# A change to a kernel

A Trainium2 kernel in raw Bass. Each change is traced through the code before it is run; then its result is given, and at the end why.

## The inputs

From the reference program:

~~~python
kernel_name = 'mk_gps_d1_gnn_r8_78e2d6'
~~~

The reference program's inputs, by name, type and shape:

~~~text
x: float32 [2500, 256]
src: int32 [42500]
dst: int32 [42500]
L0_gnn_W0: float32 [512, 256]
L0_gnn_b0: float32 [256]
L0_gnn_W1: float32 [512, 256]
L0_gnn_b1: float32 [256]
L0_gnn_W2: float32 [512, 256]
L0_gnn_b2: float32 [256]
L0_gnn_Wf: float32 [1024, 256]
L0_gnn_bf: float32 [256]
L0_mix_w_qkv: float32 [256, 768]
L0_mix_b_qkv: float32 [768]
L0_mix_kln_g: float32 [32]
L0_mix_kln_b: float32 [32]
L0_mix_vln_g: float32 [32]
L0_mix_vln_b: float32 [32]
L0_mix_w1: float32 [256, 256]
L0_mix_b1: float32 [256]
L0_mix_w2: float32 [256, 256]
L0_mix_b2: float32 [256]
L0_ffn_Wr: float32 [256, 8]
L0_ffn_br: float32 [8]
L0_ffn_ln_g: float32 [8, 256]
L0_ffn_ln_b: float32 [8, 256]
L0_ffn_W1: float32 [8, 256, 1024]
L0_ffn_b1: float32 [8, 1024]
L0_ffn_W2: float32 [8, 1024, 256]
L0_ffn_b2: float32 [8, 256]
~~~

## The kernel

This version passes the check below. Parts that the changes do not touch are left out, as marked.

~~~python
import contextlib
import numpy as np
import concourse.bass as bass
from concourse import mybir
ALU = mybir.AluOpType
ACT = mybir.ActivationFunctionType
AX_X = mybir.AxisListType.X
F32, F16 = mybir.dt.float32, mybir.dt.float16
I32, U32 = mybir.dt.int32, mybir.dt.uint32
P = 128
N = 2500
D = 256
KD = D // P
NT = (N + P - 1) // P
NP = NT * P
LAST = N - (NT - 1) * P
NC = NP // 512
# ... lines 18 to 37 left out
NE = 8
# ... lines 39 to 45 left out
WS = 64.0
AT_B = NT * NP * 2
HALF = KD * NP * 2
def split_memory(mem):
    def view(off, dims, dt):
        size = 4 if dt in (F32, I32, U32) else 2
        n = int(np.prod(dims))
        v = mem[:, off // 2:(off + n * size) // 2]
        if dt != F16:
            v = v.bitcast(dt)
        if len(dims) == 2:
            v = v.rearrange("p (a b) -> p a b", b=dims[1])
        elif len(dims) == 3:
            v = v.rearrange("p (a b c) -> p a b c", b=dims[1], c=dims[2])
        elif len(dims) == 4:
            v = v.rearrange("p (a b c d) -> p a b c d", b=dims[1], c=dims[2], d=dims[3])
        return v
    return view
def build(nc, I, out):
    ctx = contextlib.ExitStack()
    with ctx:
# ... lines 67 to 69 left out
        view = split_memory(mem)
        ps = ctx.enter_context(nc.psum_tensor("ps", [P, 8, 512], F32))
        names = {}
        def S(name):
            if name not in names:
                names[name] = ctx.enter_context(nc.semaphore(name))
            return names[name]
# ... lines 77 to 80 left out
        ht_hi = view(AT_B, [KD, NP], F16)
        ht_lo = view(AT_B + HALF, [KD, NP], F16)
# ... lines 83 to 87 left out
        ACC_B = AT_B + 4 * HALF
        acc = view(ACC_B, [NT, D], F32)
        WR_B = ACC_B + NT * D * 4
# ... lines 91 to 94 left out
        wf3_hi = view(WR_B + 18432, [KD, D], F16)
        wf3_lo = view(WR_B + 19456, [KD, D], F16)
# ... lines 97 to 107 left out
        C_B = RC_B + 15360
# ... lines 109 to 113 left out
        ident = view(C_B, [P], F32)
        ones = view(C_B + 512, [P], F32)
# ... lines 116 to 118 left out
        mv = view(C_B + 2112, [NT, 2], F32)
        rstd = view(C_B + 2304, [NT], F32)
# ... lines 121 to 136 left out
        std = view(C_B + 2640, [NT], F32)
# ... lines 138 to 165 left out
        iota_c, before, before16 = temp([NC], F32), temp([NC], F32), temp([NC], F16)
# ... lines 167 to 210 left out
        logit, mx = small([NT, NE]), small([NT, NE])
# ... lines 212 to 217 left out
        place_hot = [view(WR_B + 20480 + 2048 * i, [TQ // 2, P, 2], F16) for i in range(2)]
# ... lines 219 to 226 left out
        rs, var2, rstd2, log_b = small([NT]), small([NT]), small([NT]), small([NE])
# ... lines 228 to 235 left out
        w_slot, y_free, found, unused = small([NB]), small([NB]), small([NB]), small([NB])
        assert rt[0] <= R_B + 4096, rt[0]
        assert NB_MAIN % 2 == 0
# ... lines 239 to 245 stand in the diff
        h_hi, h_lo = view(WR_B + 11264, [2, KH, P], F16), view(WR_B + 15360, [2, KH, P], F16)
        x_in, y_out = view(WR_B + 19456, [2, D], F32), view(WR_B + 21504, [2, D], F32)
        w1_now = view(WR_B + 23552, [2, 2, KD, H], F16)
        assert WR_B + 23552 + 16384 <= C_B
# ... lines 250 to 260 stand in the diff
        NKV = NT // 2
        HOT_FOLD = 2 * NKV + 2
        HOT_H1 = HOT_FOLD + 3
# ... lines 264 to 267 left out
        BANK = (2, 3, 0, 1)
        def barrier(e):
            NBAR_i[e] = NBAR_i.get(e, 0) + 1
            e.drain().then_inc(S("phase"), 1)
            e.wait_ge(S("phase"), 5 * NBAR_i[e])
# ... lines 273 to 284 left out
        HALF_LIST += [(wf3_hi, wf3_lo, stg3), (w2_hi, w2_lo, stgw2)]
# ... lines 286 to 288 left out
        def bc(v, dims):
            return v.to_broadcast(dims)
        @block.sync
        def _(sp):
            x = I["x"]
            sp.dma_start(samp_i, I["dsamp"]).then_inc(S("samp_in"), 16)
            sp.dma_start(pair, I["dpair"]).then_inc(S("pair_in"), 16)
            for q, (t0, t1) in enumerate(X_PARTS):
                sp.dma_start(acc[:, t0:t1, :], x[t0 * P:t1 * P, :].rearrange("(t p) d -> p t d", p=P)).then_inc(S(f"x_in{q}"), 16)
            sp.wait_ge(S("pad0"), 1)
            sp.dma_start(acc[0:LAST, NT - 1, :], x[(NT - 1) * P:N, :]).then_inc(S(f"x_in{len(X_PARTS) - 1}"), 16)
            sp.dma_start(wqkv, I["L0_mix_w_qkv"].rearrange("(r p) d -> p r d", p=P)).then_inc(S("wqkv_in"), 16)
            sp.dma_start(w1, I["L0_mix_w1"].rearrange("(r p) d -> p r d", p=P)).then_inc(S("w1_in"), 16)
            for l in range(3):
                sp.dma_start(stg[:, l, 0:4, :], I[f"L0_gnn_W{l}"].rearrange("(r p) d -> p r d", p=P)).then_inc(S("w_in"), 16)
                sp.dma_start(stg[:, l, 4:6, :], I["L0_gnn_Wf"][l * D:(l + 1) * D, :].rearrange("(r p) d -> p r d", p=P)).then_inc(S("w_in"), 16)
            sp.dma_start(stg3, I["L0_gnn_Wf"][3 * D:4 * D, :].rearrange("(r p) d -> p r d", p=P)).then_inc(S("w_in"), 16)
            sp.dma_start(stgw2, I["L0_mix_w2"].rearrange("(r p) d -> p r d", p=P)).then_inc(S("w_in"), 16)
            with sp.If(unsorted(sp) > 0):
                any_barrier(sp, 1)
                for tab, dst in ((I["srcw"], any_s), (I["dstw"], any_d)):
                    rows = tab.rearrange("(p r) w -> p r w", r=EA_ROWS)
                    for o in range(0, EA, WIN):
                        n = min(WIN, EA - o)
                        sp.dma_start(dst[:, o:o + n], rows[:, o // STEP, 0:n]).then_inc(S("any_in"), 16)
                any_barrier(sp, 2)
            sp.nop()
            sp.dma_start(wr, I["L0_ffn_Wr"].rearrange("(k p) e -> p k e", p=P)).then_inc(S("wr_in"), 16)
            sp.dma_start(br, I["L0_ffn_br"].partition_broadcast(P)).then_inc(S("wr_in"), 16)
            for i in range(2 * NE):
                e, w = divmod(i, 2)
# ... lines 320 to 337 stand in the diff
            barrier(sp)
            sp.wait_ge(S("y_sum"), 1)
            for q in range(4):
                r0, r1 = q * (N // 4), (q + 1) * (N // 4)
                sp.dma_start(out[r0:r1, :].rearrange("(a b) d -> a (b d)", b=5), ysum[r0:r1, :].rearrange("(a b) d -> a (b d)", b=5)).then_inc(S("out"), 16)
            sp.wait_ge(S("out"), 16 * 4)
        @block.gpsimd
        def _(pool):
            pool.memset(bkv[0:33, :], 0.0)
            pool.memset(bout[0:34, :], 0.0).then_inc(S("bias0"), 1)
            pool.memset(ident, 0.0)
            pool.memset(below, 0.0)
            pool.memset(ones, 1.0)
            pool.memset(ones16, 1.0)
            pool.memset(onesq, 1.0)
            pool.memset(eps_ws, EPS * WS * WS)
# ... lines 354 to 365 left out
            pool.affine_select(out=ident, in_=ident, compare_op=ALU.not_equal, fill=1.0, base=0,
# ... lines 367 to 391 left out
            for l in range(3):
                pool.tensor_tensor(stg[:, l, 0:2], stg[:, l, 0:2], stg[:, l, 2:4], ALU.subtract).then_inc(S("wd"), 1)
            for i, (hi, lo, raw) in enumerate(HALF_LIST):
                pool.wait_ge(S("w_hi"), i + 1)
                pool.tensor_tensor(lo, raw, hi, ALU.subtract).then_inc(S("w_lo"), 1)
# ... lines 397 to 402 left out
            with pool.Fori(0, 3) as l:
                for c in range(NC):
                    for f in range(2):
                        n = 512 if c < NC - 1 else LASTC
                        pool.wait_ge(S("own"), 2 * NC * l + 2 * c + f + 1)
                        pool.tensor_tensor(tmp_p[:, f, 0:n], tmp_p[:, f, 0:n], has[:, c * 512:c * 512 + n], ALU.mult).then_inc(S("own_has"), 1)
            barrier(pool)
# ... lines 410 to 423 left out
            def scatter(b):
# ... lines 425 to 427 left out
                pool.indirect_dma_start(out=ysum, out_offset=bass.IndirectOffsetOnAxis(ap=y_row[:, b:b + 1], axis=0),
                                        in_=y_out[:, b % 2], in_offset=None, compute_op=ALU.add).then_inc(S(f"e_y{b % 2}"), 16)
# ... lines 430 to 434 left out
            barrier(pool)
# ... lines 436 to 451 left out
        def g_out(v, l, t, u):
            v.wait_ge(S("g_hi"), NT * l + t + 1)
            v.scalar_tensor_tensor(g_lo[:, bass.ds(t, 1), :], ps[:, BANK[u]:BANK[u] + 1, 0:D], 1.0 / WS, g_hi[:, bass.ds(t, 1), :], ALU.mult, ALU.subtract)
            v.scalar_tensor_tensor(acc[:, bass.ds(t, 1), :], ps[:, BANK[u]:BANK[u] + 1, D:2 * D], 1.0 / WS, acc[:, bass.ds(t, 1), :], ALU.mult, ALU.add).then_inc(S("g_lo"), 1)
        @block.vector
        def _(v):
            steps = [0]
            def step(ins):
                steps[0] += 1
                ins.then_inc(S("v_step"), 1)
                v.wait_ge(S("v_step"), steps[0])
            v.memset(acc[:, NT - 1, :], 0.0).then_inc(S("pad0"), 1)
# ... lines 464 to 470 left out
            v.scalar_tensor_tensor(bias_kv[0:33].rearrange("p (s c) -> p s c", c=HC), bsum[0:33].rearrange("p (s o) -> p s o", o=1).to_broadcast([33, 16, HC]),
                                   -1.0 / HC, bkv[0:33].rearrange("p (s c) -> p s c", c=HC), ALU.mult, ALU.add).then_inc(S("bias"), 1)
# ... lines 473 to 496 left out
            v.tensor_tensor(viol, viol, over, ALU.add).then_inc(S("excess"), 1)
# ... lines 498 to 512 left out
            v.wait_ge(S("std"), 1)
            step(v.reciprocal(rstd, std))
            v.tensor_scalar(msum, msum, 1.0 / HC, None, ALU.mult)
            v.scalar_tensor_tensor(nmr, mv[:, :, 0], -1.0, rstd, ALU.mult, ALU.mult).then_inc(S("norm"), 1)
            v.tensor_scalar(std, rstd, 1.0, None, ALU.add).then_inc(S("norm"), 1)
# ... lines 518 to 528 left out
            def x_low(i):
                k, c = i % 2, i // 2
                v.wait_ge(S("xt_hi"), i + 1)
                v.tensor_tensor(ht_lo[:, k, c * 512:(c + 1) * 512], ps[:, X_BANK[i], :],
                                ht_hi[:, k, c * 512:(c + 1) * 512], ALU.subtract).then_inc(S("xt_lo"), 1)
# ... lines 534 to 539 left out
            v.tensor_tensor(klo, win_s, ki, ALU.subtract).then_inc(S("keys"), 1)
# ... lines 541 to 543 left out
            v.scalar_tensor_tensor(wkv_lo, wkvc, WS, wkv_hi, ALU.mult, ALU.subtract).then_inc(S("wkv_lo"), 1)
# ... lines 545 to 547 left out
            v.sem_inc(S("f3_acc"), 4)
            v.sem_inc(S("h_lo"), 4)
            v.sem_inc(S("pre"), 2)
            def hot(b):
# ... lines 552 to 556 left out
                v.tensor_tensor(key_hot[b % 2], iota_key.rearrange("p (o n) j -> p o n j", o=1).to_broadcast([P, BG // 2, KEYS, 2]),
                                key_b.to_broadcast([P, BG // 2, KEYS, 2]), ALU.is_equal).then_inc(S("hot"), 1)
            def variances(j):
                v.wait_ge(S("kv_sq"), j + 1)
                v.tensor_reduce(kst[:, j % 2].rearrange("p t s -> p (t s)"), kv_sq[:, j % 2].rearrange("p t (s c) -> p (t s) c", c=HC), AX_X, ALU.add).then_inc(S("kv_var"), 1)
# ... lines 562 to 601 left out
            v.tensor_tensor(kvm, kvt, blockdiag.rearrange("p (o c) -> p o c", o=1).to_broadcast([P, KD, P]), ALU.mult).then_inc(S("kvm"), 1)
# ... lines 603 to 606 left out
            v.tensor_tensor(b1p, ps[:, 1, 0:KD], cols[:, 102:104], ALU.add).then_inc(S("m1_lo"), 1)
            for i in range(2 * NC):
# ... lines 609 to 612 left out
                v.tensor_tensor(h1_lo[:, 4 * c:4 * c + 4, f, :], h1f[:, f].rearrange("p (t n) -> p t n", n=P), h1_hi[:, 4 * c:4 * c + 4, f, :], ALU.subtract).then_inc(S("h1_lo"), 1)
            v.wait_ge(S("acc"), NT)
# ... lines 615 to 619 left out
            v.tensor_tensor(deg_hot, iota_gw.rearrange("p (o d) j -> p o d j", o=1).to_broadcast([P, NG // 2, GW, 2]),
                            rel_t.rearrange("p (k o j) -> p k o j", o=1, j=2).to_broadcast([P, NG // 2, GW, 2]), ALU.is_equal).then_inc(S("deg_hot"), 1)
            with v.If(unsorted(v) > 0):
# ... lines 623 to 630 left out
                with v.Fori(0, NC) as c:
                    v.tensor_copy(any_now, any_sf).then_inc(S("any_step"), 1)
                    with v.Fori(0, NC) as k:
# ... lines 634 to 640 left out
                        v.tensor_scalar(any_now, any_now, -512.0, None, ALU.add).then_inc(S("any_step"), 1)
                    v.tensor_scalar(any_df, any_df, -512.0, None, ALU.add).then_inc(S("any_next"), 1)
                    v.wait_ge(S("any_next"), c + 1)
                    v.wait_ge(S("any_step"), (NC + 1) * c + NC + 2)
                for c in range(NC):
# ... lines 646 to 649 left out
                    v.tensor_scalar(by_pair, deg, ident[:, 0:1], None, ALU.mult).then_inc(S("any_turn"), 1)
                    v.wait_ge(S("any_turn"), 2 * c + 1)
                    v.tensor_tensor(by_pair[32:33], deg[32:33], deg_tmp[32:33, :].rearrange("p (k j d) -> p k j d", j=2, d=GW), ALU.subtract).then_inc(S("any_turn"), 1)
# ... lines 653 to 655 left out
            def low_weights(i):
                e, w = divmod(i, 2)
                v.wait_ge(S("ew_hi"), i + 1)
                if i:
                    v.wait_ge(S("ew_lo"), i)
                v.scalar_tensor_tensor(w_e[e][2 * w + 1].rearrange("p k n -> p (k n)"), ew_raw[i], WS,
                                       w_e[e][2 * w].rearrange("p k n -> p (k n)"), ALU.mult, ALU.subtract).then_inc(S("ew_lo"), 1)
# ... lines 663 to 668 left out
            v.wait_ge(S("rcnt"), NC + 1)
            for l in range(3):
                if l:
# ... lines 672 to 677 stand in the diff
                        i = 2 * NC * l + 2 * c + f
                        v.wait_ge(S("h_lo"), i + 3)
                        v.tensor_tensor(tmp_t[:, f:f + 1, 0:n], ps[:, bass.ds(2 * (c % 2) + f, 1), 0:n],
                                        rcnt.rearrange("p (o n) -> p o n", o=1)[:, :, bass.ds(c * 512, n)], ALU.mult).then_inc(S("mean"), 1)
                    for f in range(2):
# ... lines 683 to 685 left out
                        v.tensor_tensor(tmp_t[:, f, 0:n], tmp_t[:, f, 0:n], tmp_p[:, f, 0:n], ALU.add).then_inc(S("pre"), 1)
                    for f in range(2):
                        i = 2 * NC * l + 2 * c + f
                        v.wait_ge(S("h_hi"), i + 1)
                        v.scalar_tensor_tensor(ht_lo[:, f, bass.ds(c * 512, n)], tmp_t[:, f, 0:n], 0.0,
                                               ht_hi[:, f, bass.ds(c * 512, n)], ALU.max, ALU.subtract).then_inc(S("h_lo"), 1)
                if l < 2:
                    with v.Fori(0, NC - 1) as c:
# ... lines 694 to 699 stand in the diff
                new_h(NC - 1, LASTC)
            for t in range(NT + 2):
                if t < NT:
                    v.wait_ge(S("f3"), t + 1)
                    v.scalar_tensor_tensor(acc[:, t], ps[:, BANK[t % 4], 0:D], 1.0 / WS, acc[:, t], ALU.mult, ALU.add).then_inc(S("f3_acc"), 1)
                if 1 <= t <= NT:
                    v.wait_ge(S("f3_acc"), t + 4)
                    v.bn_stats(st6[:, t - 1, :], acc[:, t - 1, :]).then_inc(S("bn1"), 1)
                if t >= 2:
                    v.wait_ge(S("bn1"), t - 1)
# ... lines 710 to 732 stand in the diff
            for t in range(NT):
                ins = v.max_index(top[:, t, :], mx[:, t, :], logit[:, t, :])
            step(ins)
# ... lines 736 to 738 left out
            step(v.tensor_tensor(wgt[:, 1], mx[:, :, 1], mx[:, :, 0], ALU.subtract))
            for q, hot in enumerate((hot1, hot2)):
                ins = v.tensor_tensor(hot, iota8.rearrange("p (o e) -> p o e", o=1).to_broadcast([P, NT, NE]),
                                      topf[:, :, q:q + 1].to_broadcast([P, NT, NE]), ALU.is_equal)
            ins.then_inc(S("diff"), 1)
            v.wait_ge(S("diff"), 1)
            step(v.tensor_tensor(hot12.rearrange("p e t -> p t e"), hot1, hot2, ALU.add))
            step(v.tensor_scalar(hot12[:, :, NT - 1], hot12[:, :, NT - 1], valid, None, ALU.mult))
            v.tensor_tensor_scan(cum_t.rearrange("p e t -> p (e t)"), within.rearrange("p e t -> p (e t)"),
                                 hot12.rearrange("p e t -> p (e t)"), 0.0, ALU.mult, ALU.add).then_inc(S("hot12"), 1)
            v.wait_ge(S("ranks"), 1)
            step(v.tensor_scalar(nblk_i, ps[:, 4, 0:NE], float(P - 1), None, ALU.add))
            step(v.tensor_scalar(nblk_i, nblk_i, 7, None, ALU.logical_shift_right))
            step(v.tensor_copy(nblk, nblk_i))
            step(v.tensor_tensor_scan(cs, ones[:, 0:NE], nblk, 0.0, ALU.mult, ALU.add))
            step(v.tensor_tensor(base, cs, nblk, ALU.subtract))
            step(v.scalar_tensor_tensor(rank, base.rearrange("p (e o) -> p e o", o=1).to_broadcast([P, NE, NT]), float(P),
                                        ps[:, 3, 0:NT * NE].rearrange("p (e t) -> p e t", t=NT), ALU.mult, ALU.add))
            v.tensor_tensor(hot1, hot1, rank.rearrange("p e t -> p t e"), ALU.mult)
            step(v.tensor_tensor(hot2, hot2, rank.rearrange("p e t -> p t e"), ALU.mult))
            v.tensor_reduce(slot_f[:, :, 0], hot1.rearrange("p (c t) e -> p c t e", t=4), AX_X, ALU.add)
            step(v.tensor_reduce(slot_f[:, :, 1], hot2.rearrange("p (c t) e -> p c t e", t=4), AX_X, ALU.add))
# ... lines 761 to 767 left out
            step(v.tensor_scalar(wgt[:, 0], wgt[:, 1], 1.0, None, ALU.add))
# ... lines 769 to 772 left out
            step(v.tensor_tensor(w_lo, by_chunk, w_hi, ALU.subtract))
            v.tensor_copy(node_w[:, :, :, 1, :], w_hi.rearrange("p c q (k j) -> p c (q k) j", j=2))
            step(v.tensor_copy(node_w[:, :, :, 2, :], w_lo.rearrange("p c q (k j) -> p c (q k) j", j=2)))
            for c in range(NC):
                hot_p, hot_b, hot_n = place_hot[c % 2], blk_hot[c % 2], blk_node[c % 2]
                def spread(cols8, n):
                    return cols8.rearrange("p (k o j) -> p k o j", o=1, j=2).to_broadcast([P, TQ // 2, n, 2])
                def along(row, n):
                    return row.rearrange("p (o n) j -> p o n j", o=1).to_broadcast([P, TQ // 2, n, 2])
                if c >= 2:
                    v.wait_ge(S("found"), c - 1)
                step(v.tensor_tensor(hot_b, along(iota_blk, NB), spread(slot_blk[:, c], NB), ALU.is_equal))
                v.tensor_tensor(hot_p, along(iota_pos, P), spread(place_f[:, c], P), ALU.is_equal)
# ... lines 786 to 793 stand in the diff
            v.tensor_scalar(blk_e, blk, float(NE - 1), None, ALU.min)
            v.tensor_copy(blk_n, cs[:, NE - 1:NE]).then_inc(S("blk_e"), 1)
            v.wait_ge(S("found"), NC)
            v.tensor_copy(w_slot, ps[:, 5, 2 * NB:3 * NB])
            step(v.tensor_copy(unused, ps[:, 5, 0:NB]))
            step(v.tensor_tensor(found, ps[:, 5, 3 * NB:4 * NB], unused, ALU.add))
            v.tensor_tensor(w_slot, ps[:, 5, NB:2 * NB], w_slot, ALU.add)
            v.tensor_scalar(x_row, found, -1.0, 0.0, ALU.add, ALU.max)
            step(v.tensor_scalar(unused, found, 0.5, None, ALU.is_lt))
# ... lines 803 to 809 stand in the diff
            v.sem_inc(S("e_yt"), 2)
            barrier(v)
            def expert(b):
                return v.value_load(blk_e[0:1, bass.ds(b, 1)], min_val=0, max_val=NE - 1)
            def widen(b, u, e):
# ... lines 815 to 817 left out
                for k in range(KD):
                    gcol, bcol = cols[:, bass.ds(64 + KD * e + k, 1)], cols[:, bass.ds(80 + KD * e + k, 1)]
                    ins = v.tensor_scalar(xe[:, k], ps[:, 4 + u, k * P:(k + 1) * P], gcol, bcol, ALU.mult, ALU.add)
# ... lines 821 to 824 left out
                v.tensor_tensor(xe_lo[:, u], xe, xe_hi[:, u], ALU.subtract).then_inc(S("e_xe"), 1)
# ... lines 826 to 828 left out
            def low(b, u):
                v.wait_ge(S("e_hi"), b + 1)
                v.tensor_tensor(h_lo[:, u], hf[:, u], h_hi[:, u], ALU.subtract).then_inc(S("e_lo"), 1)
            def result(b, u, e):
                v.wait_ge(S("e_yp"), b + 3)
                v.wait_ge(S("e_out"), b + 1)
                v.scalar_tensor_tensor(y_tmp[:, u:u + 1], ps[:, 6 + u:7 + u, 0:D], 1.0 / WS, b2_all[:, bass.ds(e, 1), :], ALU.mult, ALU.add).then_inc(S("e_yt"), 1)
# ... lines 836 to 866 left out
        def _(a):
# ... lines 868 to 877 left out
            a.activation(brow[0:33, :], bias_kv[0:33, :], ACT.Copy, scale=WS).then_inc(S("bias_hi"), 1)
            a.wait_ge(S("bias_in"), 16 * BIAS_DMAS)
            a.activation(bout16[0:34, :], bout[0:34, :], ACT.Copy, scale=WS).then_inc(S("bias_hi"), 1)
# ... lines 881 to 899 left out
            a.activation(std, mv[:, :, 1], ACT.Sqrt, bias=eps[:, 0:1]).then_inc(S("std"), 1)
# ... lines 901 to 905 left out
            def x_high(i):
                k, c = i % 2, i // 2
                a.wait_ge(S("xt"), i + 1)
                a.activation(ht_hi[:, k, c * 512:(c + 1) * 512], ps[:, X_BANK[i], :], ACT.Copy).then_inc(S("xt_hi"), 1)
# ... lines 910 to 912 left out
            a.activation(wkv_hi, wkvc, ACT.Copy, scale=WS).then_inc(S("wkv_hi"), 1)
            for i in range(4, 2 * NC):
                x_high(i)
            def kv_square(j):
# ... lines 917 to 919 left out
                a.activation(kv_sq[:, j % 2], ps[:, 2 * (j % 2):2 * (j % 2) + 2, :], ACT.Square, scale=1.0 / WS).then_inc(S("kv_sq"), 1)
            def kv_root(j):
                a.wait_ge(S("kv_var"), j + 1)
                a.activation(kst[:, j % 2], kst[:, j % 2], ACT.Sqrt, bias=eps_ws[:, 0:1], scale=WS * WS / HC).then_inc(S("kv_std"), 1)
            def weight_high(i):
# ... lines 925 to 927 left out
                a.activation(raw, raw, ACT.Copy, scale=WS).then_inc(S("w_ws"), 1)
                a.wait_ge(S("w_ws"), i + 1)
                a.activation(hi, raw, ACT.Copy).then_inc(S("w_hi"), 1)
            def count(u):
                c, o = u // UC, UNIT * GW * (u % UC)
                a.wait_ge(S("grp_sum"), u + 1)
                a.activation(at[:, c * NT:(c + 1) * NT, o:o + UNIT * GW].rearrange("p s (g d) -> p s g d", d=GW),
                             ps[:, 6 + u % 2, 0:UNIT * KEYS].rearrange("p (g s d) -> p s g d", g=UNIT, d=GW), ACT.Copy).then_inc(S("grp_free"), 1)
# ... lines 936 to 944 left out
            a.activation(rel_t[:, 512:NG], ps[:, 6, 2 * P:3 * P], ACT.Copy).then_inc(S("keycols"), 1)
# ... lines 946 to 949 left out
            a.activation(wqT[:, :, 0:D], ps[:, 4, :].rearrange("p (g d) -> p g d", g=KD), ACT.Copy).then_inc(S("wqT_in"), 1)
# ... lines 951 to 955 left out
            for j in range(NKV):
# ... lines 957 to 959 left out
                for t in (2 * j, 2 * j + 1):
                    a.activation(acc[:, t], acc[:, t], ACT.Identity, bias=nmr[:, t:t + 1], scale=std[:, t:t + 1]).then_inc(S("acc"), 1)
# ... lines 962 to 968 left out
            a.activation(retb, ps[:, 2:4, D], ACT.Copy)
            a.activation(mT, ps[:, 2:4, 0:D + 1], ACT.Copy).then_inc(S("mT_in"), 1)
            counts(HOT_FOLD)
            a.wait_ge(S("m1"), 1)
            a.activation(m1_hi, ps[:, 0, :].rearrange("p (k d) -> p k d", k=KD), ACT.Copy, scale=WS).then_inc(S("m1_hi"), 1)
# ... lines 974 to 977 left out
            for i in range(2 * NC):
# ... lines 979 to 982 left out
                a.activation(h1f[:, f], ps[:, 2 + i % 4, :], ACT.Gelu, bias=b1p[:, f:f + 1], scale=1.0 / WS).then_inc(S("h1f"), 1)
                a.wait_ge(S("h1f"), i + 1)
                a.activation(h1_hi[:, 4 * c:4 * c + 4, f, :], h1f[:, f].rearrange("p (t n) -> p t n", n=P), ACT.Copy).then_inc(S("h1_hi"), 1)
                counts(HOT_H1 + c, 2 * f, 2 * f + 2)
            def g_high(l, t, u):
                a.wait_ge(S("g"), NT * l + t + 1)
                a.activation(g_hi[:, bass.ds(t, 1), :], ps[:, BANK[u]:BANK[u] + 1, 0:D], ACT.Copy, scale=1.0 / WS).then_inc(S("g_hi"), 1)
# ... lines 990 to 997 left out
            def high_weights(i):
                e, w = divmod(i, 2)
                a.wait_ge(S(f"ew_in{e}"), 32)
                if i >= 2:
                    a.wait_ge(S("ew_lo"), i - 1)
                a.activation(w_e[e][2 * w].rearrange("p k n -> p (k n)"), ew_raw[i], ACT.Copy, scale=WS).then_inc(S("ew_hi"), 1)
            for l in range(3):
                if l:
# ... lines 1006 to 1011 stand in the diff
                        a.wait_ge(S("own_sum"), NC * l + c + 1)
# ... lines 1013 to 1018 stand in the diff
                        a.activation(ht_hi[:, f, bass.ds(c * 512, n)], tmp_t[:, f, 0:n], ACT.Relu).then_inc(S("h_hi"), 1)
                if l < 2:
                    with a.Fori(0, NC - 1) as c:
                        new_h(c, 512)
                else:
                    for c in range(NC - 1):
                        new_h(c, 512)
# ... lines 1026 to 1049 stand in the diff
            barrier(a)
            a.preload_act_table(ACT.Gelu)
            def result(b, stores, u):
# ... lines 1053 to 1055 left out
                a.activation(y_out[:, u], y_tmp[:, u], ACT.Identity, scale=w_slot[:, bass.ds(b, 1)]).then_inc(S("e_out"), 1)
            def gelu(b, u, finished=None):
# ... lines 1058 to 1060 left out
                for j in range(KH):
# ... lines 1062 to 1065 left out
                    ins = a.activation(hf[:, u, j], ps[:, 2 * u + j // 4, (j % 4) * P:(j % 4 + 1) * P], ACT.Gelu,
                                       bias=cols[:, bass.ds(KH * e + j, 1)], scale=1.0 / WS)
# ... lines 1068 to 1070 left out
                a.activation(h_hi[:, u], hf[:, u], ACT.Copy).then_inc(S("e_hi"), 1)
# ... lines 1072 to 1075 left out
            with a.Fori(2, NPAIR) as bb:
# ... lines 1077 to 1086 left out
        def _(pe):
            def three(out_, w_hi, w_lo, x_hi, x_lo, first, last):
                pe.matmul(out_, w_hi, x_hi, start=first, stop=False)
                pe.matmul(out_, w_hi, x_lo, start=False, stop=False)
                return pe.matmul(out_, w_lo, x_hi, start=False, stop=last)
# ... lines 1092 to 1099 left out
            pe.matmul(ps[0:1, 1, 0:1], ones[:, 0:1], viol, start=True, stop=True).then_inc(S("badsum"), 1)
# ... lines 1101 to 1218 left out
            for t in range(NT):
# ... lines 1220 to 1225 left out
                for k in range(KD):
                    three(bank[:, D:2 * D], h1_hi[:, t, k], h1_lo[:, t, k], w2_hi[:, k], w2_lo[:, k], False, False)
                pe.matmul(bank[:, D:2 * D], sel[0:34, :], bout16[0:34, :], start=False, stop=True).then_inc(S("g"), 1)
                sums(HOT_G + t // 2, 2 * (t % 2), 2 * (t % 2) + 2)
            with pe.If(unsorted(pe) > 0):
                any_barrier(pe, 1)
                with pe.Fori(0, NC) as c:
                    with pe.Fori(0, NC) as k:
# ... lines 1234 to 1240 left out
                        with pe.Fori(1, EA - 1) as e:
# ... lines 1242 to 1248 left out
            for l in range(3):
                if l:
                    with pe.Fori(0, NC) as c:
                        pe.wait_ge(S("h_lo"), 2 * NC * (l - 1) + 2 * c + 6)
                        pe.wait_ge(S("mean"), 2 * NC * l - 2)
                        for u in range(4):
# ... lines 1255 to 1259 left out
                            for k in range(KD):
                                wbh, wbl = (w[:, l, k].rearrange("p w d -> p (w d)") for w in (wbf_hi, wbf_lo))
                                ins = three(ps[:, BANK[u], :], ht_hi[:, k, n], ht_lo[:, k, n], wbh, wbl, k == 0, k == KD - 1)
                            ins.then_inc(S("g"), 1)
# ... lines 1264 to 1277 stand in the diff
                                                start=s_ == 0 and part == 0, stop=s_ == NT - 1 and part == 1)
                    ins.then_inc(S("agg"), 1)
                if l == 0:
                    pe.wait_ge(S("grp_free"), NU)
                    neighbours(0, 512)
                    pe.wait_ge(S("deg_hot"), 1)
                    for c in range(NC):
                        pe.matmul(ps[:, DEG_BANK[c], :].rearrange("p (k j d) -> p k j d", j=2, d=GW), onesq,
                                  deg_hot[:, 64 * c:64 * (c + 1)].rearrange("p k d j -> p k j d"), start=True, stop=True).then_inc(S("deg"), 1)
# ... lines 1287 to 1295 stand in the diff
                if t % 4 == 0:
                    pe.wait_ge(S("h_lo"), 2 * NC * 2 + 2 * (t // 4) + 6)
                if t % 4 == 0:
                    pe.wait_ge(S("mean"), 2 * NC * 3 - 2)
# ... lines 1300 to 1329 stand in the diff
            pe.matmul(ps[:, 4, 0:NE], ones, cum_t[:, :, NT - 1], start=True, stop=True).then_inc(S("ranks"), 1)
            for c in range(NC):
                pe.wait_ge(S("place"), c + 1)
# ... lines 1333 to 1340 left out
            barrier(pe)
            def turn(b, bb, u):
                pe.wait_ge(S(f"e_x{u}"), 16 * (bb + 1))
                pe.wait_ge(S("e_xe"), b + 1)
                for k in range(KD):
                    ins = pe.transpose(ps[:, 4 + u, k * P:(k + 1) * P], x_in[:, u, k * P:(k + 1) * P], ident)
                ins.then_inc(S("e_turned"), 1)
            def hidden(b, u):
# ... lines 1349 to 1351 left out
                for j in range(KH):
                    for k in range(KD):
                        js = slice(j * P, (j + 1) * P)
                        ins = three(ps[:, 2 * u + j // 4, (j % 4) * P:(j % 4 + 1) * P], w1_now[:, u, 0, k, js], w1_now[:, u, 1, k, js],
# ... lines 1356 to 1408 left out
~~~

## The check

Each version is built for the chip and then run in the instruction-level simulator with its race detector on. The run must end, and the outputs must be finite and agree with the reference within bounds. A version can fail by a data race, a semaphore race, a deadlock, NaN or inf, wrong values, a read of memory that it has not written, or a refusal by the build. The simulator fills memory that was never written with NaN and refuses most reads of bytes that still belong to an earlier tile. The race detector takes semaphore waits and drains, with what follows from them, as order. Queue order serves between TensorE's matmuls and transposes, except in the row-tile case below; on another engine it does not order a compute instruction's write after an earlier compute instruction's read, whatever the distance. It also counts as data races, when nothing orders them, two engines on one PSUM bank and 32-partition quadrant, reads included; two matmuls from different row tiles of one tiling mode into one bank and quadrant; and two Pool instructions in which different Q7 cores both read or both write the same 16 partitions, the cores being counted from each operand's start partition. A wait on an engine's compute instruction covers its earlier compute instructions. Most reads of SBUF or PSUM bytes last written under another tensor's name are refused, padding included.

## Change 1, to the kernel above

~~~diff
--- before.py
+++ after.py
@@ -239,7 +239,11 @@
         wr, br = view(R_B + 4096, [KD, NE], F32), view(R_B + 4096 + 64, [NE], F32)
         blk_ge = view(RC_B + 13824, [NB, NE], F32)
         xn2 = view(WR_B, [NT, D], F32)
-        yT = view(WR_B + 20480, [2, 2 * KD, P], F32)
+        accT = view(WR_B + 6144, [8 * P], F32)
+        wf3x_hi, wf3x_lo = view(WR_B + 12288, [KD, D + NE], F16), view(WR_B + 13344, [KD, D + NE], F16)
+        l_early, l_late = view(WR_B + 14400, [NT, NE], F32), view(WR_B + 15040, [NT, NE], F32)
+        wrc = view(WR_B + 15680, [KD, NE], F32)
+        wf3_f, wf3T = view(WR_B, [KD, D], F32), view(WR_B + 3072, [KD, D], F32)
         xe = view(WR_B, [KD, P], F32)
         xe_hi, xe_lo = view(WR_B + 1024, [2, KD, P], F16), view(WR_B + 2048, [2, KD, P], F16)
         hf = view(WR_B + 3072, [2, KH, P], F32)
@@ -250,11 +254,9 @@
         PHASES1 = 3
         NPAIR = NB_MAIN // 2
         BIAS_DMAS = 6
-        Y_DVE = 8
-        SPLIT_AFTER = ((), (), (0, 1), (2, 3, 4, 5))
+        SPLIT_AFTER = ((), (), (0, 1), (2, 3, 4, 5, 6, 7))
         IN_LAYER = sum(len(p) for p in SPLIT_AFTER)
-        BESIDE = 2 * NE - IN_LAYER - 9
-        EARLY = 9
+        L_PARTS = {1: (0, 1), 2: (2, 3), 3: (4,)}
         X_PARTS = ((0, 6), (6, 13), (13, NT - 1))
         DEG_BANK = (4, 2, 3, 6, 7)
         X_BANK = (4, 5, 6, 7, 2, 3, 0, 1, 2, 3)
@@ -320,18 +322,15 @@
                 if i < RAW_IN_AT:
                     sp.wait_ge(S("agg"), 2 * NC + -(-(8192 * i + 12288 + 8192) // (AT_B // NC)))
                 if i == RAW_IN_AT:
+                    barrier(sp)
                     sp.wait_ge(S("f3"), NT)
                 src = (I["L0_ffn_W1"], I["L0_ffn_W2"])[w][e].rearrange("(k p) n -> p k n", p=P)
                 sp.dma_start(ew_raw[i].rearrange("p (k n) -> p k n", k=(KD, KH)[w]), src).then_inc(S(f"ew_in{e}"), 16)
-            barrier(sp)
             for q in range(NC):
                 sp.dma_start(ysum[q * 512:(q + 1) * 512, :].rearrange("(t p) d -> p t d", p=P), acc[:, 4 * q:4 * q + 4, :]).then_inc(S("sum_init"), 16)
             sp.dma_start(ysum[NP:NP + P, :], acc[:, 0, :]).then_inc(S("sum_init"), 16)
             for q in range(NC):
-                if 4 * (q + 1) <= Y_DVE:
-                    sp.wait_ge(S("y_first"), 4 * (q + 1))
-                else:
-                    sp.wait_ge(S("y"), 4 * (q + 1) - Y_DVE)
+                sp.wait_ge(S("y"), 4 * (q + 1))
                 sp.dma_start(xrows[q * 512:(q + 1) * 512, :].rearrange("(t p) d -> p t d", p=P), xn2[:, 4 * q:4 * q + 4, :]).then_inc(S("xrows"), 16)
             sp.wait_ge(S("ew_lo"), 2 * NE)
             sp.dma_start(b2_all, I["L0_ffn_b2"].rearrange("e d -> (e d)").partition_broadcast(P)).then_inc(S("b2_in"), 16)
@@ -672,6 +671,19 @@
                     with v.Fori(0, NC) as c:
                         for u in range(4):
                             g_out(v, l, 4 * c + u, u)
+                if l == 2:
+                    v.tensor_tensor(wf3_f, wf3_hi, wf3_lo, ALU.add).then_inc(S("wf3_f"), 1)
+                    v.tensor_copy(wf3x_hi[:, :, 0:D], wf3_hi)
+                    v.tensor_copy(wf3x_lo[:, :, 0:D], wf3_lo)
+                def early_logits(c):
+                    if c == 0:
+                        v.wait_ge(S("wr_sum"), 1)
+                        v.scalar_tensor_tensor(wrc, ps[:, 4, 0:NE].rearrange("p (o e) -> p o e", o=1).to_broadcast([P, KD, NE]), -1.0 / D, wr, ALU.mult, ALU.add).then_inc(S("wrc"), 1)
+                        v.wait_ge(S("wl_hi"), 1)
+                        v.tensor_tensor(wf3x_lo[:, :, D:D + NE], ps[:, 4, NE:NE + KD * NE].rearrange("p (k e) -> p k e", e=NE), wf3x_hi[:, :, D:D + NE], ALU.subtract).then_inc(S("wl_lo"), 1)
+                    for i in L_PARTS.get(c, ()):
+                        v.wait_ge(S("l_sum"), i + 1)
+                        v.tensor_copy(l_early[:, 4 * i:4 * i + 4, :].rearrange("p t e -> p (t e)"), ps[:, 4 + 2 * (c % 2), 0:4 * NE]).then_inc(S("l_early"), 1)
                 def new_h(c, n):
                     v.wait_ge(S("agg"), NC * l + c + 1)
                     for f in range(2):
@@ -694,6 +706,7 @@
                         new_h(c, 512)
                 else:
                     for c in range(NC - 1):
+                        early_logits(c)
                         new_h(c, 512)
                         for i in SPLIT_AFTER[c]:
                             low_weights(i)
@@ -710,23 +723,19 @@
                     ins = v.bn_aggr(mv[:, t - 2, :], st6[:, t - 2, :])
             ins.then_inc(S("stats"), 1)
             barrier(v)
+            v.wait_ge(S("l_late"), NT)
+            v.tensor_tensor(logit, l_early, l_late, ALU.add)
             v.wait_ge(S("std"), 2)
             step(v.reciprocal(rstd, std))
             step(v.tensor_tensor(var2, mv[:, :, 1], rstd, ALU.mult))
             v.tensor_tensor(var2, var2, rstd, ALU.mult).then_inc(S("stats"), 1)
+            step(v.tensor_tensor(logit, logit, rstd.rearrange("p (t o) -> p t o", o=1).to_broadcast([P, NT, NE]), ALU.mult))
+            v.wait_ge(S("wr_in"), 32)
+            step(v.tensor_tensor(logit, logit, br.rearrange("p (o e) -> p o e", o=1).to_broadcast([P, NT, NE]), ALU.add))
             v.wait_ge(S("std"), 3)
             step(v.reciprocal(rstd2, std))
             step(v.tensor_tensor(rs, rstd, rstd2, ALU.mult))
             v.scalar_tensor_tensor(nmr, mv[:, :, 0], -1.0, rs, ALU.mult, ALU.mult).then_inc(S("nmr"), 1)
-            for t in range(Y_DVE):
-                v.tensor_scalar(xn2[:, t, :], acc[:, t, :], mv[:, t, 0:1], rs[:, t:t + 1], ALU.subtract, ALU.mult).then_inc(S("y_first"), 1)
-            for i in range(IN_LAYER, IN_LAYER + EARLY):
-                low_weights(i)
-            v.wait_ge(S("logits"), NT // 2)
-            v.wait_ge(S("wr_in"), 32)
-            step(v.tensor_tensor(logit, ps[:, 2, 0:NT * NE].rearrange("p (t e) -> p t e", e=NE),
-                                 std.rearrange("p (t o) -> p t o", o=1).to_broadcast([P, NT, NE]), ALU.mult))
-            step(v.tensor_tensor(logit, logit, br.rearrange("p (o e) -> p o e", o=1).to_broadcast([P, NT, NE]), ALU.add))
             for t in range(NT):
                 ins = v.max(mx[:, t, :], logit[:, t, :])
             step(ins)
@@ -786,8 +795,6 @@
                 v.tensor_scalar(hot_n[:, :, 3], hot_b, node_lo[:, 0:1], None, ALU.mult)
                 v.tensor_tensor(hot_n[:, :, 0:3], hot_b.rearrange("p k (g n) j -> p k g n j", g=1).to_broadcast([P, TQ // 2, 3, NB, 2]),
                                 node_w[:, c].rearrange("p k g (o j) -> p k g o j", o=1).to_broadcast([P, TQ // 2, 3, NB, 2]), ALU.mult).then_inc(S("place"), 1)
-                if c < BESIDE:
-                    low_weights(IN_LAYER + EARLY + c)
             step(v.tensor_tensor(blk_ge, blk.rearrange("p (b o) -> p b o", o=1).to_broadcast([P, NB, NE]),
                                  cs.rearrange("p (o e) -> p o e", o=1).to_broadcast([P, NB, NE]), ALU.is_ge))
             step(v.tensor_reduce(blk, blk_ge, AX_X, ALU.add))
@@ -803,7 +810,7 @@
             step(v.tensor_tensor(unused, unused, y_free, ALU.mult))
             v.scalar_tensor_tensor(y_row, found, -1.0, unused, ALU.add, ALU.add).then_inc(S("rows_known"), 1)
             v.wait_ge(S("blk_e"), 1)
-            for i in range(IN_LAYER + EARLY + BESIDE, 2 * NE):
+            for i in range(IN_LAYER, 2 * NE):
                 low_weights(i)
             v.sem_inc(S("e_xe"), 2)
             v.sem_inc(S("e_lo"), 2)
@@ -1006,6 +1013,17 @@
                     with a.Fori(0, NC) as c:
                         for u in range(4):
                             g_high(l, 4 * c + u, u)
+                def early_logits(c):
+                    if c == 0:
+                        a.wait_ge(S("wf3T"), 1)
+                        a.activation(wf3T.rearrange("p k d -> p (k d)"), ps[:, 5, :], ACT.Copy).then_inc(S("wf3T_in"), 1)
+                        a.wait_ge(S("wl"), 1)
+                        a.activation(wf3x_hi[:, :, D:D + NE], ps[:, 4, NE:NE + KD * NE].rearrange("p (k e) -> p k e", e=NE), ACT.Copy).then_inc(S("wl_hi"), 1)
+                    for i in L_PARTS.get(c, ()):
+                        a.wait_ge(S("accT"), i + 1)
+                        if i:
+                            a.wait_ge(S("l_sum"), i)
+                        a.activation(accT.rearrange("p (b n) -> p b n", n=512), ps[:, 4 + 2 * (c % 2):6 + 2 * (c % 2), :], ACT.Copy).then_inc(S("accT_in"), 1)
                 def new_h(c, n):
                     for f in range(2):
                         i = 2 * NC * l + 2 * c + f
@@ -1013,6 +1031,8 @@
                         a.wait_ge(S("pre"), i + 1)
                         a.activation(tmp_p[:, f:f + 1, 0:n], ps[:, bass.ds(4 + 2 * (c % 2) + f, 1), 0:n], ACT.Identity,
                                      bias=cols[:, 96 + 2 * l + f:97 + 2 * l + f], scale=1.0 / WS).then_inc(S("own"), 1)
+                    if l == 2:
+                        early_logits(c)
                     for f in range(2):
                         i = 2 * NC * l + 2 * c + f
                         a.wait_ge(S("pre"), i + 3)
@@ -1026,24 +1046,26 @@
                         for i in SPLIT_AFTER[c]:
                             high_weights(i)
                 new_h(NC - 1, LASTC)
+            a.preload_act_table(ACT.Sqrt)
+            for t in range(NT):
+                a.wait_ge(S("f3_acc"), t + 5)
+                a.activation(l_late[:, t, :], ps[:, BANK[t % 4], D:D + NE], ACT.Copy, scale=1.0 / WS).then_inc(S("l_late"), 1)
             barrier(a)
             a.wait_ge(S("stats"), 2)
             a.activation(std, mv[:, :, 1], ACT.Sqrt, bias=eps[:, 0:1]).then_inc(S("std"), 1)
             a.wait_ge(S("stats"), 3)
             a.activation(std, var2, ACT.Sqrt, bias=eps[:, 0:1]).then_inc(S("std"), 1)
             a.wait_ge(S("nmr"), 1)
-            for t in range(Y_DVE, NT):
+            def second_norm(t):
                 a.activation(xn2[:, t, :], acc[:, t, :], ACT.Identity, bias=nmr[:, t:t + 1], scale=rs[:, t:t + 1]).then_inc(S("y"), 1)
-            for h in range(NT // 2):
-                if h:
-                    high_weights(IN_LAYER + h - 1)
-                a.wait_ge(S("yT"), h + 1)
-                if h >= 2:
-                    a.wait_ge(S("logits"), h - 1)
-                a.activation(yT[:, h % 2], ps[:, h % 2, :].rearrange("p (k n) -> p k n", n=P), ACT.Copy).then_inc(S("yT_in"), 1)
+            for t in range(8):
+                second_norm(t)
+            a.preload_act_table(ACT.Exp)
             a.wait_ge(S("diff"), 1)
             a.activation(wgt[:, 1], wgt[:, 1], ACT.Exp).then_inc(S("wexp"), 1)
-            for i in range(IN_LAYER + EARLY, 2 * NE):
+            for t in range(8, NT):
+                second_norm(t)
+            for i in range(IN_LAYER, 2 * NE):
                 high_weights(i)
             a.sem_inc(S("e_gelu"), 2)
             a.sem_inc(S("e_out"), 2)
@@ -1264,14 +1286,61 @@
                 def own(c, n):
                     cs = bass.ds(c * 512, n)
                     pe.wait_ge(S("h_lo"), 2 * (NC * l + c) + 2)
+                    if l == 2 and c == 2:
+                        pe.wait_ge(S("wl_lo"), 1)
+                    if l == 2 and c > 2:
+                        pe.wait_ge(S("l_early"), L_PARTS[c - 2][-1] + 1)
                     for f in range(2):
                         fs = slice(f * P, (f + 1) * P)
                         for k in range(KD):
                             ins = three(ps[:, bass.ds(4 + 2 * (c % 2) + f, 1), 0:n], wd_hi[:, l, k, fs], wd_lo[:, l, k, fs], ht_hi[:, k:k + 1, cs], ht_lo[:, k:k + 1, cs], k == 0, k == KD - 1)
                     ins.then_inc(S("own_sum"), 1)
+                def router_weights(c):
+                    pe.wait_ge(S("wr_in"), 32)
+                    pe.wait_ge(S("own"), 2 * NC * l + 2)
+                    for k in range(KD):
+                        ins = pe.matmul(ps[:, 4, 0:NE], ones, wr[:, k], start=k == 0, stop=k == KD - 1)
+                    ins.then_inc(S("wr_sum"), 1)
+                    pe.wait_ge(S("wf3_f"), 1)
+                    for k in range(KD):
+                        for q in range(KD):
+                            ins = pe.transpose(ps[:, 5, k * D + q * P:k * D + (q + 1) * P], wf3_f[:, q, k * P:(k + 1) * P], ident)
+                    ins.then_inc(S("wf3T"), 1)
+                def last_to_logits(c):
+                    pe.wait_ge(S("wf3T_in"), 1)
+                    pe.wait_ge(S("wrc"), 1)
+                    for q in range(KD):
+                        for k in range(KD):
+                            ins = pe.matmul(ps[:, 4, NE + q * NE:NE + (q + 1) * NE], wf3T[:, k, q * P:(q + 1) * P], wrc[:, k], start=k == 0, stop=k == KD - 1)
+                    ins.then_inc(S("wl"), 1)
+                def turn_residual(c, i):
+                    pe.wait_ge(S("own"), 2 * (NC * l + c) + 2)
+                    pe.wait_ge(S("l_early"), i) if i else None
+                    for u in range(8):
+                        t, k = 4 * i + u // KD, u % KD
+                        ins = pe.transpose(ps[:, 4 + 2 * (c % 2) + u // 4, (u % 4) * P:(u % 4 + 1) * P], acc[:, t, k * P:(k + 1) * P], ident)
+                    ins.then_inc(S("accT"), 1)
+                def logits(c, i):
+                    pe.wait_ge(S("accT_in"), i + 1)
+                    for u in range(8):
+                        t, k = u // KD, u % KD
+                        ins = pe.matmul(ps[:, 4 + 2 * (c % 2), t * NE:(t + 1) * NE], accT[:, u * P:(u + 1) * P], wrc[:, k], start=k == 0, stop=k == KD - 1)
+                    ins.then_inc(S("l_sum"), 1)
+                def early_logits(c, s_):
+                    if c == 0 and s_ == 8:
+                        router_weights(c)
+                    if c == 0 and s_ == 14:
+                        last_to_logits(c)
+                    for q, i in enumerate(L_PARTS.get(c, ())):
+                        if s_ == 3 + 8 * q:
+                            turn_residual(c, i)
+                        if s_ == 7 + 8 * q:
+                            logits(c, i)
                 def neighbours(c, n):
                     pe.wait_ge(S("g_lo"), NT * (l + 1) + 4)
                     for s_ in range(NT):
+                        if l == 2:
+                            early_logits(c, s_)
                         for f in range(2):
                             for part, g_ in enumerate((g_hi, g_lo)):
                                 ins = pe.matmul(ps[:, bass.ds(2 * (c % 2) + f, 1), 0:n], g_[:, s_, f * P:(f + 1) * P], at[:, bass.ds(c * NT + s_, 1), 0:n],
@@ -1287,9 +1356,14 @@
                     pe.wait_ge(S("rcnt"), 1)
                     own(0, 512)
                     pe.wait_ge(S("rcnt"), NC)
-                with pe.Fori(1 if l == 0 else 0, NC - 1) as c:
-                    own(c, 512)
-                    neighbours(c, 512)
+                if l < 2:
+                    with pe.Fori(1 if l == 0 else 0, NC - 1) as c:
+                        own(c, 512)
+                        neighbours(c, 512)
+                else:
+                    for c in range(NC - 1):
+                        own(c, 512)
+                        neighbours(c, 512)
                 own(NC - 1, LASTC)
                 neighbours(NC - 1, LASTC)
             for t in range(NT):
@@ -1300,30 +1374,13 @@
                 if t % 4 == 2:
                     pe.wait_ge(S("mean"), 2 * NC * 3)
                 pe.wait_ge(S("f3_acc"), t + 1)
+                if t >= 4:
+                    pe.wait_ge(S("l_late"), t - 3)
                 n = slice(t * P, (t + 1) * P)
                 for k in range(KD):
-                    ins = three(ps[:, BANK[t % 4], 0:D], ht_hi[:, k, n], ht_lo[:, k, n], wf3_hi[:, k], wf3_lo[:, k], k == 0, k == KD - 1)
+                    ins = three(ps[:, BANK[t % 4], 0:D + NE], ht_hi[:, k, n], ht_lo[:, k, n], wf3x_hi[:, k], wf3x_lo[:, k], k == 0, k == KD - 1)
                 ins.then_inc(S("f3"), 1)
             barrier(pe)
-            pe.wait_ge(S("wr_in"), 32)
-            for h in range(NT // 2 + 1):
-                if h < NT // 2:
-                    if 2 * h < Y_DVE:
-                        pe.wait_ge(S("y_first"), 2 * h + 2)
-                    else:
-                        pe.wait_ge(S("y"), 2 * h + 2 - Y_DVE)
-                    if h >= 2:
-                        pe.wait_ge(S("yT_in"), h - 1)
-                    for i in range(2 * KD):
-                        t, k = 2 * h + i // KD, i % KD
-                        ins = pe.transpose(ps[:, h % 2, i * P:(i + 1) * P], xn2[:, t, k * P:(k + 1) * P], ident)
-                    ins.then_inc(S("yT"), 1)
-                if h:
-                    pe.wait_ge(S("yT_in"), h)
-                    for i in range(2 * KD):
-                        t, k = 2 * (h - 1) + i // KD, i % KD
-                        ins = pe.matmul(ps[:, 2, t * NE:(t + 1) * NE], yT[:, (h - 1) % 2, i], wr[:, k], start=k == 0, stop=k == KD - 1)
-                    ins.then_inc(S("logits"), 1)
             pe.wait_ge(S("hot12"), 1)
             pe.matmul(ps[:, 3, 0:NT * NE], below, hot12.rearrange("p e t -> p (e t)"), start=True, stop=False)
             pe.matmul(ps[:, 3, 0:NT * NE], ones, cum_t.rearrange("p e t -> p (e t)"), start=False, stop=True)
~~~

### Trace

1. Hunks in order.
 - Views: `yT` goes. `accT`, `wf3x_hi/lo`, `l_early`, `l_late`, `wrc`, `wf3_f` and `wf3T` come, all inside WR_B..WR_B+15744.
 - Constants: `SPLIT_AFTER[3]` grows to items 2..7, so `IN_LAYER` is 8. `L_PARTS` is new.
 - Sync queue: `barrier(sp)` moves to `i == RAW_IN_AT`, and `y_first` goes.
 - Vector: weight copies, `early_logits`, the logit sum; the first eight norms and the interleaved `low_weights` go.
 - Scalar: `early_logits`, the `l_late` copies, all 20 second norms, table preloads.
 - Tensor: `router_weights`, `last_to_logits`, `turn_residual` and `logits` on banks 4..7; layer 2 unrolled; f3 output widened to 264 columns; the old logits loop goes.

2. Bytes of the new views, relative to WR_B: `wf3_f` 0..2048, `wf3T` 3072..5120, `accT` 6144..10240, `wf3x_hi` 12288..13344, `wf3x_lo` 13344..14400, `l_early` 14400..15040, `l_late` 15040..15680, `wrc` 15680..15744. None overlap. The older owners (lines 91 to 94) are left out. The sizes of `wd_hi`, `wd_lo` (3072 each) and `wbf_hi`, `wbf_lo` (6144 each) sum to 18432, where `wf3_hi` starts. In that order the new views sit on layers 0 and 1 only, and `wd` of layer 2 (2048..3072 and 5120..6144) is spared.

3. Are layers 0 and 1 finished when these bytes are written? Vector writes `wf3_f` after `g_out` of layer 2, which waits `g_hi` up to 60. Scalar's `g_high` waited `g`, and PE issues those g matmuls after layer 1's `own` and `neighbours`. That orders the writes behind all reads of `wd[0..1]` and all of `wbf`. Scalar writes `wf3T` and `accT` after waits on PE increments that come later still.

4. Algebra. The old code scaled the twice-normed product by the second std, giving `((acc-mean)*rstd)@wr + br`. The new `wrc = wr - colsum/D` makes `acc@wrc` mean-free; `ones` as stationary over both k puts the column sum on every partition. `wf3_hi+wf3_lo` is WS times the weight. The transposes put d of block k at `k*D+q*P`, and `wf3T[:, k, q*P:...]` is stationary with `wrc[:, k]`, so wf3@wrc results. `l_late` divides by WS. `acc` read at layer 2 holds everything but f3, since `neighbours` waits `g_lo` of 64. The sum times `rstd` plus `br` matches.

5. Banks 4 and 5 in c=0, layer 2. `router_weights` at s_=8 waits `own` ≥ 22, so Scalar has finished reading both. Column sums go to bank 4 and transposes to bank 5. Vector reads bank 4 after `wr_sum`, and PE writes bank 4 again at s_=14 only after `wrc`. Scalar reads bank 4 after `wl`, and Vector reads it after `wl_hi`. Bank 5's read ends before `wf3T_in`, which PE awaits. `own(2)` waits `wl_lo`. No pair is left unordered.

6. Start flags: in `last_to_logits` q=1's start clears the bank's bits after q=0 has finished. The PSUM page of the Trainium skill says only bits are cleared, not data, so q=0's columns stand. The open groups of `neighbours` are in banks 0..3, untouched.

7. Residual parts. c=1, i=0: the turn at s_=3 waits `own` ≥ 24 and writes banks 6 and 7; Scalar copies both to `accT`; `logits` at s_=7 waits `accT_in` 1 and writes bank 6; Vector copies after `l_sum` 1. i=1 waits `l_early` ≥ 1, and Scalar's second `accT` write waits `l_sum` ≥ 1, so PE has read the first. c=2 takes i=2,3 in banks 4 and 5; c=3 takes i=4 in 6 and 7. `own(3)` waits `l_early` 2 and `own(4)` waits 4. All 20 tiles are written.

8. Can PE's new waits form a cycle? In `neighbours(1)` PE stops at s_=3 for Scalar's own of c=1. Scalar reaches it after c=0's Relu, which needs Vector's `new_h(0)`, which needs agg 11, already given by `neighbours(0)`. Vector's `early_logits(0)` needs `wr_sum` and `wl_hi`, both inside `neighbours(0)`. Vector's `early_logits(1)` precedes `new_h(1)` and needs only PE's running part and Scalar's copies. At c=3, Vector's `low_weights(0..1)` need `ew_hi`, which Scalar gave before `new_h(3)`. The queue runs dry nowhere.

9. Weights 6 and 7 inside the layer: their loads wait agg 10+ceil(69632/20480)=14 and ceil(77824/20480)=4, again 14. Scalar and Vector take them after `new_h(3)`, which itself needs agg 14. `RAW_IN_AT` is left out. The raw slots run 8192 bytes from 12288 inside the 102400 bytes of `at`, so slots 0..10 fit; the printed f3 wait suits a boundary near 11, beyond 7. The moved barrier then stands behind loads that need agg 15 at most, and no engine needs a later slot before its own barrier.

10. f3 widened: 264 fp32 columns fit one bank. Vector reads 0:256, and Scalar waits `f3_acc` ≥ t+5, exactly after that read. PE at t≥4 waits `f3_acc` t+1 and `l_late` t-3, both being tile t-4. First trip t=4: `l_late` 1, tile 0. Last t=19: 16, tile 15. The wide weights come from Vector before `wl_lo`, which PE awaited at `own(2)`.

11. `xn2` covers `l_early` and `l_late` (tiles 14 and 15). Vector reads them in the logit sum, then passes several `step` waits before `nmr`, which Scalar awaits before `second_norm`. The in-place logit operations are each in `step`; the first add is covered by the wait of `step(v.reciprocal(rstd, std))`.

12. Removed blocks: the waits on `y_first`, `yT`, `yT_in` and `logits` go with their increments. `y` reaches 20, as the sync queue's last 4*(q+1) requires. `high_weights(10)` waits `ew_lo` 9, met once Vector arrives at its tail loop; Vector needs Scalar before that only for `wexp`, issued earlier. `wr` is read early by PE after `wr_in` 32, and by Vector after `wr_sum`.

13. Operands: each Vector instruction has one PSUM input at most, Pool gets none, and PE reads SBUF only. Copy and Identity are filler in every table set, so the preloads hurt nothing.

14. No fault is found. The riskiest access is the reuse of banks 4..7 by turned residuals between two `own` chunks; `pe.wait_ge(S("l_early"), L_PARTS[c - 2][-1] + 1)` closes it. The remaining doubt lies in the unseen weight layout and `RAW_IN_AT`. The forecast is a pass.

Verdict before the run: it passes the check (chance of passing: 83 in 100).

### Result

The version passed the check. It also gave the right result on a Trainium2 chip.

## Why change 1 passed

A near version failed with a data race:

~~~text
PsumBankConflict: PSUM bank conflict (core 0): DVE READ(ps) and the earlier Activation READ(ps) both use PSUM bank 2, partitions 0-31, and nothing orders them: the earlier instruction is Activation instruction #435 and engine DVE is only synchronized with Activation instructions through #434.
Prior Instruction I-3783 : ACT Activation wait:S[f3]>=1 out=[dt.float32@mem_set+44720:[[52992, 128], [1, 8]]] in=[dt.float32@ps_set+1280:[[4096, 128], [1, 8]], 0, 0.015625, 0] func=ActivationFunctionType.Copy  update:S[l_late]++1
[cut]
~~~

From that version to this one:

~~~diff
--- before.py
+++ after.py
@@ -1049,5 +1049,5 @@
             a.preload_act_table(ACT.Sqrt)
             for t in range(NT):
-                a.wait_ge(S("f3"), t + 1)
+                a.wait_ge(S("f3_acc"), t + 5)
                 a.activation(l_late[:, t, :], ps[:, BANK[t % 4], D:D + NE], ACT.Copy, scale=1.0 / WS).then_inc(S("l_late"), 1)
             barrier(a)
~~~

The place most easily broken is the final f3 loop. PE now writes 264 columns per tile into one bank. Vector reads columns 0:256 into `acc` and Scalar reads `D:D+NE` into `l_late`. The columns are disjoint but the bank and partitions are the same. The check's own statement counts two engines on one PSUM bank and quadrant as a race, reads included, and the PSUM page gives the same rule for the chip.

`a.wait_ge(S("f3_acc"), t + 5)` keeps it right. `f3_acc` starts at 4 through `v.sem_inc(S("f3_acc"), 4)`, so t + 5 is reached when Vector's read of tile t completes: 5 for t=0, 24 for t=19. On the other side PE reuses the bank only after `f3_acc` t+1 and `l_late` t-3, both tile t-4.

The near version waited `f3` t+1, as Vector's own read does, so PE released both readers together. Its message shows Scalar's instruction with `wait:S[f3]>=1`, reading at element 1280 = 2*512 + 256, which is bank 2 (`BANK[0]`), column 256. The Vector instruction is not named; it is likely the f3 `scalar_tensor_tensor` of tile 0. Vector knew Scalar only through #434, and the conflicting read was #435.

The trace in hindsight. The forecast was right. Step 10 decided it: Scalar waits `f3_acc` t+5, "exactly after that read". Step 14 named banks 4..7 as the riskiest access, whereas the near version failed in bank 2; step 10 had closed that place.

Step 12 is false in "Vector needs Scalar before that only for `wexp`": Vector also waits `l_late` 20 and `std` 2 and 3. Scalar issues all of these before `high_weights(8)`, so the conclusion stands.

Step 10 is inexact in "The wide weights come from Vector": Scalar writes the added columns of `wf3x_hi`, and Vector waits `wl_hi` before it issues `wl_lo`, so PE's wait at `own(2)` still covers them. Step 8 places Vector's `low_weights(0..1)` at c=3, but `SPLIT_AFTER[2]` holds them, so they run at the end of c=2; Scalar gives their `ew_hi` after its own `new_h(2)`, and no cycle follows.

Steps 2 and 3 rested on the left-out layout of `wd` and `wbf`, and step 9 on `RAW_IN_AT`. The pass shows no fault from either in the run made.

To carry over. When a second engine is added to read other columns of a PSUM bank that one engine already reads, in the same 32-partition quadrant, check that something orders the two reads, such as a wait on the first reader's completion, directly or through another engine, and not only a wait on the matmul both depend on.
